# A change to a kernel

A Trainium2 kernel in raw Bass. Each change is traced through the code before it is run; then its result is given, and at the end why.

## The inputs

From the reference program:

~~~python
kernel_name = 'mk_cond_resid_d2_seqx_r4_4d42ba'
~~~

The reference program's inputs, by name, type and shape:

~~~text
x: float32 [32, 256, 256]
cond_1024: float32 [32, 256]
L0_cond_base_up: float32 [256, 256]
L0_cond_base_down: float32 [256, 256]
L0_cond_ln_gamma: float32 [256]
L0_cond_ln_beta: float32 [256]
L0_cond_W1: float32 [256, 256]
L0_cond_bias1: float32 [256]
L0_cond_W2: float32 [256, 8192]
L0_cond_bias2: float32 [8192]
L1_cond_W: float32 [256, 512]
L1_cond_b: float32 [256]
L1_cond_alpha: float32 [256]
~~~

## The kernel

This version passes the check below. Parts that the changes do not touch are left out, as marked.

~~~python
from contextlib import ExitStack
import concourse.bass as bass
from concourse import mybir
F32 = mybir.dt.float32
BF16 = mybir.dt.bfloat16
F16 = mybir.dt.float16
ACT = mybir.ActivationFunctionType
ALU = mybir.AluOpType
AX = mybir.AxisListType
P = 128
EPS = 1e-5
VARIANCE = 6
def build(nc, x, cond, base_up, base_down, gamma, beta, W1, bias1, W2, bias2, W, b, alpha, out):
    B, T, D = x.shape
    C = D // P
    R = W2.shape[1] // (4 * D)
    TB = 512 // B
    NBLK = T // TB
    TOK = B * TB
    BG = P // R
    G = B // BG
    HALF = TOK // 2
    TILE_B = P // TB
    TILES = TOK // P
    assert C == 2 and G == 2 and TILES == 4 and NBLK % 2 == 0 and NBLK >= 6
    with ExitStack() as ctx:
        def sb(name, shape, dt=F32):
            return ctx.enter_context(nc.sbuf_tensor(name, shape, dt))
        def bank(name):
            return ctx.enter_context(nc.psum_tensor(name, [P, 512], F32))
        def sem(name):
            return ctx.enter_context(nc.semaphore(name))
        pre_gate = [[bank(f"pre_gate{p}{m}") for m in range(C)] for p in range(2)]
        mlp = [bank(f"mlp{m}") for m in range(C)]
        rank_ps = bank("rank_ps")
        turn = bank("turn")
        ident = sb("ident", [P, P])
        mask = sb("mask", [P, TILE_B, TB])
        w_nat = sb("w_nat", [P, C, 2 * D])
        wT = sb("wT", [P, 2 * C, D])
        wh_rest = sb("wh_rest", [P, C, D])
        wh_part = sb("wh_part", [P, 3, C, D], BF16)
        down = sb("down", [P, C, D])
        up_nat = sb("up_nat", [P, C, D])
        upT = sb("upT", [P, C, D])
        ones_bf = sb("ones_bf", [P, TOK], BF16)
        b_rows = sb("b_rows", [P, D])
        b_rest = sb("b_rest", [P, D])
        b_hi = sb("b_hi", [P, D], BF16)
# ... lines 50 to 59 stand in the diff
        cond_sq = sb("cond_sq", [B, D])
        cond_n = sb("cond_n", [B, D])
        stat = sb("stat", [B, 8])
        cols = sb("cols", [P, 4, C])
        leak_col = sb("leak_col", [P, C])
        condT = sb("condT", [P, C, B])
        cT = sb("cT", [P, C, B])
        hidT0 = sb("hidT0", [P, C, B])
        x_nat = sb("x_nat", [P, 2, TILES, D])
        xT = sb("xT", [P, 2, C, TOK])
        u_sb = sb("u_sb", [P, G, 2, P])
        v_sb = sb("v_sb", [P, G, 2, P])
        hid = sb("hid", [P, C, TOK])
        zp = sb("zp", [P, 2, C, TB, B, 2])
        h_all = sb("h_all", [P, 2, C, TB, B])
        yT = sb("yT", [P, 2, C, TOK])
        y_nat = sb("y_nat", [P, 2, TILES, D])
        gl = sb("gl", [P, C, B, 2])
        pre = sb("pre", [P, C, B, 2])
        h_hi = sb("h_hi", [P, C, B], F16)
# ... lines 80 to 91 stand in the diff
        y_stored = [sem(f"y_stored{p}") for p in range(2)]
        x_turned, x_copied = sem("x_turned"), sem("x_copied")
        y_turned, y_copied = sem("y_turned"), sem("y_copied")
        u_made, u_masked = sem("u_made"), sem("u_masked")
        v_made, v_masked = sem("v_made"), sem("v_masked")
        mid_made, hid_made = sem("mid_made"), sem("hid_made")
        mlp_made, z_made = sem("mlp_made"), sem("z_made")
        y_made = sem("y_made")
        gate_in, gate_out = sem("gate_in"), sem("gate_out")
        pre_made = sem("pre_made")
        hi_made, h_made, lo_made = sem("hi_made"), sem("h_made"), sem("lo_made")
        leaked = sem("leaked")
        def wait(eng, s, value):
            if not isinstance(value, int) or value > 0:
                eng.wait_ge(s, value)
# ... lines 107 to 115 left out
                body(n, n % 2, n // 2, n + 2 < NBLK, n + 1 < NBLK, True)
        block = ctx.enter_context(nc.Block())
        @block.sync
        def _(sp):
            def load_x(n, p):
                for q in range(TILES):
                    sp.dma_start(x_nat[:, p, q, :],
                                 x[q * TILE_B:(q + 1) * TILE_B, bass.ds(n * TB, TB), :]
                                 ).then_inc(x_landed[p], 16)
            def store_y(n, p, half):
# ... lines 126 to 147 stand in the diff
                    load_x(n + 3, 1 - p)
                if back:
                    for half in range(2):
                        wait(sp, y_copied, 4 * (n - 1) + 2 * half + 2)
                        store_y(n - 1, 1 - p, half)
            sp.wait_ge(x_turned, 2)
            load_x(2, 0)
            each_block(sp, body, peeled=4)
            for half in range(2):
                sp.wait_ge(y_copied, 4 * (NBLK - 1) + 2 * half + 2)
                store_y(NBLK - 1, (NBLK - 1) % 2, half)
            for p in range(2):
# ... lines 160 to 173 stand in the diff
                               base=0, pattern=[[-1, P]], channel_multiplier=1).then_inc(s_ident, 1)
            pool.memset(mask[:, :, :], 1.0).then_inc(s_mask, 1)
            pool.wait_ge(s_mask, 1)
            for rows in (slice(0, P // 2), slice(P // 2, P)):
                pool.affine_select(out=mask[rows], in_=mask[rows], compare_op=ALU.is_ge, fill=0.0,
                                   base=0, pattern=[[-R, TILE_B], [0, TB]], channel_multiplier=1).then_inc(s_mask, 1)
            pool.wait_ge(s_mask, 3)
# ... lines 181 to 186 stand in the diff
                if half == 0:
                    pe.wait_ge(x_landed[p], landed(n, p))
                    wait(pe, x_copied, 4 * n)
                    wait(pe, y_copied, 4 * (n - 3))
                else:
                    pe.wait_ge(x_copied, 4 * n + 2)
                for c in range(C):
                    for q in range(2):
                        mm = pe.transpose(turn[:, (2 * c + q) * P:(2 * c + q + 1) * P],
                                          x_nat[:, p, 2 * half + q, c * P:(c + 1) * P], ident[:, :])
                mm.then_inc(x_turned, 1)
            def turn_y(n, p, half):
                pe.wait_ge(y_made, 4 * n + 2 * half + 2)
                if half == 0:
                    pe.wait_ge(x_copied, 4 * min(n + 4, NBLK) if isinstance(n, int) else 4 * (n + 4))
                else:
                    pe.wait_ge(y_copied, 4 * n + 2)
                for q in range(2):
                    for c in range(C):
                        t0 = (2 * half + q) * P
                        mm = pe.transpose(turn[:, (2 * q + c) * P:(2 * q + c + 1) * P],
                                          yT[:, p, c, t0:t0 + P], ident[:, :])
                mm.then_inc(y_turned, 1)
# ... lines 210 to 218 stand in the diff
                    mm.then_inc(made, 1)
# ... lines 220 to 249 stand in the diff
                base(upT, hid[:, :, :], m, k, halves)
            def up_adapter(n, m):
                pe.wait_ge(v_masked, 4 * (n + 1))
                for g in range(G):
                    mm = pe.matmul(mlp[m][:, g * HALF:(g + 1) * HALF], a1T[:, g, m * P:(m + 1) * P],
                                   v_sb[:, g, :, :].rearrange("p j t -> p (j t)"), start=False, stop=(g == G - 1), skip_group_check=True)
                mm.then_inc(mlp_made, 1)
            def gate_bias(n, p, m):
# ... lines 258 to 292 stand in the diff
                    project_hid(n + 1, 0)
                if mid and s == 1:
                    project_hid(n + 1, 1)
                    up_base(n + 1, 0, 0, (0,))
                if mid and s == 2:
                    up_base(n + 1, 0, 0, (1,))
                    up_base(n + 1, 0, 1)
                if front and s == 3:
                    turn_x(n + 2, p, 1)
                if mid and s == 3:
                    up_base(n + 1, 1, 0)
                if mid and s == 4:
                    up_base(n + 1, 1, 1)
                    gate_bias(n + 1, q, 0)
                if mid and s == 5:
                    up_adapter(n + 1, 0)
                    gate_bias(n + 1, q, 1)
                if mid and s == 6:
                    up_adapter(n + 1, 1)
                if front and s == 7:
                    project_x(n + 2, p, 0)
                    project_x(n + 2, p, 1)
                if back and s == 8:
                    turn_y(n - 1, q, 0)
                if front and s == 8:
                    down_base(n + 2, p, 0, 0)
                if front and s == 9:
                    down_base(n + 2, p, 0, 1)
                if front and s == 10:
                    down_adapter(n + 2, 0)
                    down_base(n + 2, p, 1, 0, (0,))
                if back and s == 11:
                    turn_y(n - 1, q, 1)
                if front and s == 11:
                    down_base(n + 2, p, 1, 0, (1,))
                    down_base(n + 2, p, 1, 1, (0,))
                if front and s == 12:
                    down_base(n + 2, p, 1, 1, (1,))
                    down_adapter(n + 2, 1)
                if mid and s == 13:
                    gate_z(n + 1, q, 0, 0)
                    gate_z(n + 1, q, 1, 0, (0,))
                if mid and s == 14:
                    gate_z(n + 1, q, 1, 0, (1,))
                    gate_z(n + 1, q, 0, 1, (0,))
                if mid and s == 15:
                    gate_z(n + 1, q, 0, 1, (1,))
                    gate_z(n + 1, q, 1, 1)
            def step(n, p, s):
                if not (isinstance(n, int) and n == 0 and s == 0):
                    done = 2 * (TB * n + s) - 2
                    for k in range(C):
                        pe.wait_ge(hi_made, done + k + 1)
                        for m in range(C):
                            for w in range(3):
                                pe.matmul(pre_gate[p][m][:, s * B:(s + 1) * B],
                                          wh_part[:, w, k, m * P:(m + 1) * P], h_hi[:, k, :],
                                          start=False, stop=False, skip_group_check=True)
                    for k in range(C):
                        pe.wait_ge(lo_made, done + k + 1)
                        for m in range(C):
                            for w in range(2):
                                mm = pe.matmul(pre_gate[p][m][:, s * B:(s + 1) * B],
                                               wh_part[:, w, k, m * P:(m + 1) * P], h_lo[:, k, :],
                                               start=False, stop=(k == C - 1 and w == 1),
                                               skip_group_check=True)
                            if k == C - 1:
                                mm.then_inc(gate_in, 1)
            def turned(dst, src, n_in=P):
                pe.transpose(dst, src, ident[0:n_in, 0:n_in]).then_inc(s_prep_pe, 1)
# ... lines 363 to 431 stand in the diff
                    side_work(s, n, p, front, mid, back)
            each_block(nc.tensor, body)
            turn_y(NBLK - 1, (NBLK - 1) % 2, 0)
            turn_y(NBLK - 1, (NBLK - 1) % 2, 1)
        @block.scalar
        def _(act):
            def copy_x(n, p, half, c):
                if c == 0:
                    act.wait_ge(x_turned, 2 * n + half + 1)
                    wait(act, z_made, 4 * (n - 1))
                act.activation(xT[:, p, c, half * HALF:(half + 1) * HALF],
                               turn[:, c * HALF:(c + 1) * HALF], ACT.Copy).then_inc(x_copied, 1)
            def copy_y(n, p, half, q):
                if q == 0:
                    act.wait_ge(y_turned, 2 * n + half + 1)
                    if half == 0:
# ... lines 448 to 458 stand in the diff
                for c in range(C):
                    act.wait_ge(gate_in, t2 + c + 1)
                    act.activation(gl[:, c, :, 0], pre_gate[p][c][:, s * B:(s + 1) * B],
                                   ACT.Tanh, scale=0.5).then_inc(gate_out, 1)
                for c in range(C):
                    act.wait_ge(pre_made, t2 + c + 1)
                    act.activation(h_hi[:, c, :], pre[:, c, :, 1], ACT.Tanh).then_inc(hi_made, 1)
                    act.activation(h_all[:, p, c, s, :], pre[:, c, :, 1], ACT.Tanh).then_inc(h_made, 1)
            def side_work(s, n, p, front, mid, back):
                q = 1 - p
                if front and s in (1, 2):
                    copy_x(n + 2, p, 0, s - 1)
                if front and s in (4, 5):
                    copy_x(n + 2, p, 1, s - 4)
                if back and s in (9, 10):
                    copy_y(n - 1, q, 0, s - 9)
                if front and s in (11, 12):
                    gelu_piece(n + 2, 0, s - 11)
                if back and s in (12, 13):
# ... lines 478 to 497 stand in the diff
                    step(n, p, s)
                    side_work(s, n, p, front, mid, back)
            each_block(nc.scalar, body)
            for half in range(2):
                for q in range(2):
                    copy_y(NBLK - 1, (NBLK - 1) % 2, half, q)
        @block.vector
        def _(dve):
            def mask_piece(n, made, masked, dst, g, j):
                if g == 0 and j == 0:
                    dve.wait_ge(made, n + 1)
                rows = slice(j * P // 2, (j + 1) * P // 2)
                dve.tensor_tensor(dst[rows, g, j, :], rank_ps[rows, g * P:(g + 1) * P],
                                  mask[rows, :, :].rearrange("p b s -> p (b s)"), ALU.mult).then_inc(masked, 1)
            def y_piece(n, p, g, c):
                if g == 0 and c == 0:
                    dve.wait_ge(h_made, 2 * TB * (n + 1))
                    wait(dve, y_turned, 2 * (n - 1))
                bs = slice(g * BG, (g + 1) * BG)
                dve.scalar_tensor_tensor(
                    yT[:, p, c, g * HALF:(g + 1) * HALF].rearrange("p (b s) -> p b s", b=BG),
                    zp[:, p, c, :, bs, 1].rearrange("p s b -> p b s"), 2.0,
                    h_all[:, p, c, :, bs].rearrange("p s b -> p b s"), ALU.mult, ALU.add).then_inc(y_made, 1)
            def z_piece(n, p, m, g):
                if g == 0:
                    dve.wait_ge(mlp_made, 2 * n + m + 1)
                    if m == 0:
                        wait(dve, y_made, 4 * (n - 1))
                c0 = g * HALF
                dve.scalar_tensor_tensor(
                    zp[:, p, m, :, g * BG:(g + 1) * BG, 1].rearrange("p s b -> p b s"),
                    mlp[m][:, c0:c0 + HALF].rearrange("p (b s) -> p b s", b=BG), 0.5,
                    xT[:, p, m, c0:c0 + HALF].rearrange("p (b s) -> p b s", b=BG),
                    ALU.mult, ALU.add).then_inc(z_made, 1)
            def leak_h(c, state, p, s):
                dve.scalar_tensor_tensor(gl[:, c, :, 1], state, leak_col[:, c:c + 1],
                                         zp[:, p, c, s, :, 1], ALU.mult, ALU.add).then_inc(leaked, 1)
            def step(n, p, s, front, mid, back):
                t = TB * n + s
                for c in range(C):
                    dve.wait_ge(gate_out, 2 * t + c + 1)
                    dve.wait_ge(leaked, 2 * t + c + 1)
                    dve.tensor_tensor_scan(pre[:, c, :, :].rearrange("p b j -> p (b j)"),
                                           zp[:, p, c, s, :, :].rearrange("p b j -> p (b j)"),
                                           gl[:, c, :, :].rearrange("p b j -> p (b j)"),
                                           0.0, ALU.mult, ALU.add).then_inc(pre_made, 1)
# ... lines 544 to 548 left out
                if not (isinstance(n, int) and t == T - 1):
                    if s == TB - 1:
                        dve.wait_ge(z_made, 4 * (n + 2))
                    for c in range(C):
                        leak_h(c, h_all[:, p, c, s, :], *((p, s + 1) if s < TB - 1 else (1 - p, 0)))
            def side_work(s, n, p, front, mid, back):
                q = 1 - p
                if back and s in (0, 1):
                    y_piece(n - 1, q, 0, s)
                if mid and s in (2, 3):
                    for j in range(2):
                        mask_piece(n + 1, v_made, v_masked, v_sb, s - 2, j)
                if back and s in (4, 5):
                    y_piece(n - 1, q, 1, s - 4)
                if mid and s in (6, 7):
                    z_piece(n + 1, q, 0, s - 6)
                if mid and s in (8, 9):
                    z_piece(n + 1, q, 1, s - 8)
            def late_side_work(s, n, p, front):
                if front and s in (8, 9):
                    for j in range(2):
                        mask_piece(n + 2, u_made, u_masked, u_sb, s - 8, j)
            chain = [0]
            def link(ins):
                chain[0] += 1
                ins.then_inc(s_dve, 1)
                dve.wait_ge(s_dve, chain[0])
            dve.memset(b_rows[:, :], 0.0).then_inc(s_zero, 1)
            dve.wait_ge(s_x0, 16)
            link(dve.tensor_reduce(stat[:, 0:1], cond_sb[:, :], AX.X, ALU.add))
            link(dve.tensor_scalar(stat[:, 1:2], stat[:, 0:1], 1.0 / D, None, ALU.mult))
            link(dve.tensor_scalar(cond_n[:, :], cond_sb[:, :], stat[:, 1:2], None, ALU.subtract))
            link(dve.tensor_tensor(cond_sq[:, :], cond_n[:, :], cond_n[:, :], ALU.mult))
            link(dve.tensor_reduce(stat[:, 5:6], cond_sq[:, :], AX.X, ALU.add))
            link(dve.tensor_scalar(stat[:, 2:3], stat[:, 5:6], 1.0 / D, EPS, ALU.mult, ALU.add))
            dve.wait_ge(s_act, 1)
            link(dve.reciprocal(stat[:, 4:5], stat[:, 3:4]))
# ... lines 586 to 607 stand in the diff
            link(dve.tensor_copy(wh_part[:, 1, :, :], wh_rest[:, :, :]))
            link(dve.tensor_tensor(wh_part[:, 2, :, :], wh_rest[:, :, :], wh_part[:, 1, :, :], ALU.subtract))
            link(dve.memset(b_part[:, :], 0.0))
            link(dve.tensor_copy(b_hi[:, :], b_rows[:, :]))
            link(dve.tensor_tensor(b_rest[:, :], b_rows[:, :], b_hi[:, :], ALU.subtract))
            link(dve.tensor_copy(b_mid[:, :], b_rest[:, :]))
# ... lines 614 to 651 stand in the diff
                    late_side_work(s, n, p, front)
            each_block(nc.vector, body)
            for g in range(G):
                for c in range(C):
                    y_piece(NBLK - 1, (NBLK - 1) % 2, g, c)
_INS = ["x", "cond_1024", "L0_cond_base_up", "L0_cond_base_down", "L0_cond_ln_gamma", "L0_cond_ln_beta",
        "L0_cond_W1", "L0_cond_bias1", "L0_cond_W2", "L0_cond_bias2", "L1_cond_W", "L1_cond_b",
        "L1_cond_alpha"]
def kernel(**inputs):
# ... lines 661 to 674 left out
~~~

## The check

Each version is built for the chip and then run in the instruction-level simulator with its race detector on. The run must end, and the outputs must be finite and agree with the reference within bounds. A version can fail by a data race, a semaphore race, a deadlock, NaN or inf, wrong values, a read of memory that it has not written, or a refusal by the build. The simulator fills memory that was never written with NaN and refuses most reads of bytes that still belong to an earlier tile.

## Change 1, to the kernel above

~~~diff
--- before.py
+++ after.py
@@ -50,10 +50,10 @@
         b_mid = sb("b_mid", [P, D], BF16)
         b_part = sb("b_part", [P, D], BF16)
         w1 = sb("w1", [P, C, D])
-        w2 = sb("w2", [P, C, 4, D * R])
-        bias2_sb = sb("bias2_sb", [P, D * R])
-        w_all = sb("w_all", [P, D * R])
-        adapt = sb("adapt", [P, 4, C, G, BG, R])
+        w2 = sb("w2", [P, 2, 2, C, 4, P * R // 2])
+        biasT = sb("biasT", [P, 4, C, R])
+        w_all = sb("w_all", [P, 2, P * R])
+        adapt = sb("adapt", [P, 4, C, B, R])
         a1T = sb("a1T", [P, G, D])
         b2T = sb("b2T", [P, G, D])
         cond_sb = sb("cond_sb", [B, D])
@@ -80,12 +80,15 @@
         h_lo = sb("h_lo", [P, C, B], F16)
         s_small, s_w, s_base, s_w1, s_bias2, s_x0 = (sem(n) for n in (
             "small_landed", "w_landed", "base_landed", "w1_landed", "bias2_landed", "cond_landed"))
-        s_w2 = [sem(f"w2_landed{j}") for j in range(4)]
+        s_w2 = [[sem(f"w2_landed{j}{k}") for k in range(C)] for j in range(4)]
         s_zero = sem("zeroed")
         s_ident, s_mask = sem("ident_ready"), sem("mask_ready")
         s_dve, s_act = sem("dve_chain"), sem("act_chain")
         s_prep_pe, s_prep_ev = sem("prep_matmul"), sem("prep_evacuated")
-        s_wgen, s_wev = sem("adapters_made"), sem("adapters_copied")
+        s_wgen, s_wcopy = sem("adapters_made"), sem("adapters_copied")
+        s_wturn, s_adapt = sem("adapters_turned"), sem("adapters_ready")
+        s_rows_ps, s_rows = sem("adapter_rows_turned"), sem("adapter_rows_ready")
+        s_pairs = sem("pairs_cleared")
         s_normed = sem("conditioning_normed")
         s_hid0 = sem("adapter_hidden_ready")
         x_landed = [sem(f"x_landed{p}") for p in range(2)]
@@ -126,22 +129,19 @@
                 for q in (2 * half, 2 * half + 1):
                     sp.dma_start(out[q * TILE_B:(q + 1) * TILE_B, bass.ds(n * TB, TB), :],
                                  y_nat[:, p, q, :]).then_inc(y_stored[p], 16)
+            def load_w2(stage, piece):
+                view = W2.rearrange("(k p) (t g j n) -> k t j p g n", p=P, t=2, g=4, j=2)
+                for k in range(C):
+                    sp.dma_start(w2[:, stage, piece, k, :, :], view[k, 1 - stage, piece]
+                                 ).then_inc(s_w2[2 * stage + piece][k], 16)
             sp.dma_start(cond_sb[:, :], cond).then_inc(s_x0, 16)
-            for i, v in enumerate((gamma, beta, bias1, alpha)):
-                sp.dma_start(cols[:, i, :], v.rearrange("(c p) -> p c", p=P),
-                             allow_slow_non_contiguous=True).then_inc(s_small, 16)
-            sp.wait_ge(s_zero, 1)
-            for i in range(3):
-                sp.dma_start(b_rows[32 * i:32 * i + 1, :], b.rearrange("(a d) -> a d", a=1)).then_inc(s_small, 16)
             sp.dma_start(w1[:, :, :], W1.rearrange("(c p) n -> p c n", p=P)).then_inc(s_w1, 16)
-            w2_v = W2.rearrange("(c p) (q n) -> p c q n", p=P, q=4)
-            for j in range(4):
-                for c in range(C):
-                    sp.dma_start(w2[:, c, :, j * 512:(j + 1) * 512],
-                                 w2_v[:, c, :, j * 512:(j + 1) * 512]).then_inc(s_w2[j], 16)
-                if j == 1:
-                    load_x(0, 0)
+            load_x(0, 0)
+            load_w2(0, 0)
+            load_w2(0, 1)
             load_x(1, 1)
+            load_w2(1, 0)
+            load_w2(1, 1)
             def body(n, p, i, front, mid, back):
                 if not isinstance(n, int) or n + 3 < NBLK:
                     sp.wait_ge(x_turned, 2 * (n + 2))
@@ -160,14 +160,9 @@
                 sp.wait_ge(y_stored[p], 16 * TILES * NBLK // 2)
         @block.gpsimd
         def _(pool):
-            for c in range(C):
-                pool.dma_start(w_nat[:, c, :], W[c * P:(c + 1) * P, :]).then_inc(s_w, 16)
+            pool.dma_start(w_nat[:, :, :], W.rearrange("(c p) n -> p c n", p=P)).then_inc(s_w, 16)
+            pool.dma_start(up_nat[:, :, :], base_up.rearrange("(c p) n -> p c n", p=P)).then_inc(s_base, 16)
             pool.dma_start(down[:, :, :], base_down.rearrange("(c p) n -> p c n", p=P)).then_inc(s_base, 16)
-            pool.dma_start(up_nat[:, :, :], base_up.rearrange("(c p) n -> p c n", p=P)).then_inc(s_base, 16)
-            bias2_v = bias2.rearrange("(q o n) -> q o n", q=4, o=1)
-            for q in range(4):
-                pool.dma_start(bias2_sb[q * B:(q + 1) * B, :],
-                               bias2_v[q].broadcast_to([B, D * R])).then_inc(s_bias2, 16)
             pool.memset(ident[:, :], 0.0).then_inc(s_ident, 1)
             pool.wait_ge(s_ident, 1)
             pool.affine_select(out=ident[:, :], in_=ident[:, :], compare_op=ALU.not_equal, fill=1.0,
@@ -181,6 +176,8 @@
             for rows in (slice(0, P // 2), slice(P // 2, P)):
                 pool.affine_select(out=mask[rows], in_=mask[rows], compare_op=ALU.is_ge, fill=0.0,
                                    base=R - 1, pattern=[[R, TILE_B], [0, TB]], channel_multiplier=-1).then_inc(s_mask, 1)
+            pool.wait_ge(s_mask, 5)
+            pool.memset(zp[:, :, :, :, :, 0].rearrange("p a c s b -> p (a c s b)"), 0.0).then_inc(s_pairs, 1)
         @block.tensor
         def _(pe):
             def turn_x(n, p, half):
@@ -210,9 +207,9 @@
             def project(q, src, g, made):
                 for k in range(C):
                     for j in range(2):
-                        t0 = (2 * g + j) * P
+                        t0, b0 = (2 * g + j) * P, (2 * g + j) * TILE_B
                         mm = pe.matmul(rank_ps[j * P // 2:(j + 1) * P // 2, g * P:(g + 1) * P],
-                                       adapt[:, q, k, g, j * TILE_B:(j + 1) * TILE_B, :]
+                                       adapt[:, q, k, b0:b0 + TILE_B, :]
                                        .rearrange("p b r -> p (b r)"),
                                        src[:, k, t0:t0 + P], start=(k == 0), stop=(k == C - 1))
                 if g == G - 1:
@@ -220,30 +217,31 @@
             def project_x(n, p, g):
                 if g == 0:
                     pe.wait_ge(x_copied, 4 * (n + 1))
-                    wait(pe, v_masked, 4 * n)
+                    if not (isinstance(n, int) and n == 1):
+                        wait(pe, v_masked, 4 * n)
                 project(2, xT[:, p, :, :], g, u_made)
             def project_hid(n, g):
                 if g == 0:
                     pe.wait_ge(u_masked, 4 * (n + 1))
                     pe.wait_ge(hid_made, 4 * (n + 1))
                 project(1, hid[:, :, :], g, v_made)
-            def base(weights, src, m, k, halves):
+            def base(weights, src, m, k, halves, banks=mlp):
                 if len(halves) == 2:
-                    pe.matmul(mlp[m][:, :], weights[:, k, m * P:(m + 1) * P], src[:, k, :],
+                    pe.matmul(banks[m][:, :], weights[:, k, m * P:(m + 1) * P], src[:, k, :],
                               start=(k == 0), stop=False, skip_group_check=True)
                 else:
                     c0 = halves[0] * HALF
-                    pe.matmul(mlp[m][:, c0:c0 + HALF], weights[:, k, m * P:(m + 1) * P],
+                    pe.matmul(banks[m][:, c0:c0 + HALF], weights[:, k, m * P:(m + 1) * P],
                               src[:, k, c0:c0 + HALF], start=(k == 0 and c0 == 0), stop=False,
                               skip_group_check=True)
-            def down_base(n, p, m, k, halves=(0, 1)):
-                if k == 0 and 0 in halves:
+            def down_base(n, p, m, k, halves=(0, 1), banks=mlp):
+                if k == 0 and 0 in halves and banks is mlp:
                     wait(pe, z_made, 4 * (n - 1) + 2 * (m + 1))
-                base(down, xT[:, p, :, :], m, k, halves)
-            def down_adapter(n, m):
+                base(down, xT[:, p, :, :], m, k, halves, banks)
+            def down_adapter(n, m, banks=mlp):
                 pe.wait_ge(u_masked, 4 * (n + 1))
                 for g in range(G):
-                    mm = pe.matmul(mlp[m][:, g * HALF:(g + 1) * HALF], b2T[:, g, m * P:(m + 1) * P],
+                    mm = pe.matmul(banks[m][:, g * HALF:(g + 1) * HALF], b2T[:, g, m * P:(m + 1) * P],
                                    u_sb[:, g, :, :].rearrange("p j t -> p (j t)"), start=False, stop=(g == G - 1), skip_group_check=True)
                 mm.then_inc(mid_made, 1)
             def up_base(n, m, k, halves=(0, 1)):
@@ -258,35 +256,16 @@
                 wait(pe, gate_out, 2 * TB * (n - 1))
                 pe.matmul(pre_gate[p][m][:, :], b_part[:, m * P:(m + 1) * P], ones_bf[:, :],
                           start=True, stop=False, skip_group_check=True)
-            def gate_z(n, p, m, k, halves=(0, 1)):
+            def gate_z(n, p, m, k, halves=(0, 1), stop=False):
                 pe.wait_ge(z_made, 4 * n + 2 * (k + 1))
                 s0, s1 = halves[0] * TB // 2, (halves[-1] + 1) * TB // 2
-                pe.matmul(pre_gate[p][m][:, s0 * B:s1 * B], wT[:, C + k, m * P:(m + 1) * P],
-                          zp[:, p, k, s0:s1, :, 1].rearrange("p s b -> p (s b)"),
-                          start=False, stop=False, skip_group_check=True)
-            def first_half(n, p):
-                turn_x(n, p, 0)
-                turn_x(n, p, 1)
-                for g in range(G):
-                    project_x(n, p, g)
-                for m in range(C):
-                    for k in range(C):
-                        down_base(n, p, m, k)
-                    down_adapter(n, m)
-            def second_half(n, p):
-                for g in range(G):
-                    project_hid(n, g)
-                for m in range(C):
-                    for k in range(C):
-                        up_base(n, m, k)
-                    up_adapter(n, m)
-                for m in range(C):
-                    gate_bias(n, p, m)
-                for k in range(C):
-                    for m in range(C):
-                        gate_z(n, p, m, k)
+                return pe.matmul(pre_gate[p][m][:, s0 * B:s1 * B], wT[:, C + k, m * P:(m + 1) * P],
+                                 zp[:, p, k, s0:s1, :, 1].rearrange("p s b -> p (s b)"),
+                                 start=False, stop=stop, skip_group_check=True)
             def side_work(s, n, p, front, mid, back):
                 q = 1 - p
+                if not back and s in (0, 1, 2, 3):
+                    gate_z(0, 0, s % 2, s // 2, (1,))
                 if front and s == 0:
                     turn_x(n + 2, p, 0)
                 if mid and s == 0:
@@ -363,69 +342,104 @@
             pe.wait_ge(s_ident, 2)
             pe.wait_ge(s_normed, 1)
             for c in range(C):
-                turned(turn[:, c * B:(c + 1) * B], cond_sb[:, c * P:(c + 1) * P], B)
+                turned(rank_ps[:, c * B:(c + 1) * B], cond_sb[:, c * P:(c + 1) * P], B)
             for c in range(C):
-                turned(turn[:, (C + c) * B:(C + c + 1) * B], cond_n[:, c * P:(c + 1) * P], B)
+                turned(rank_ps[:, (C + c) * B:(C + c + 1) * B], cond_n[:, c * P:(c + 1) * P], B)
+            pe.wait_ge(s_w, 16)
+            for i in range(2 * C):
+                for j in range(C):
+                    c0 = ((i % 2) * C + j) * P
+                    mm = pe.transpose(pre_gate[1][i // 2][:, c0:c0 + P],
+                                      w_nat[:, j, i * P:(i + 1) * P], ident[:, :])
+                if i % 2:
+                    mm.then_inc(s_prep_pe, 1)
             pe.wait_ge(s_w1, 16)
             pe.wait_ge(s_prep_ev, 1)
             for m in range(C):
                 for k in range(C):
-                    mm = pe.matmul(mlp[0][:, m * B:(m + 1) * B], w1[:, k, m * P:(m + 1) * P], cT[:, k, :],
+                    mm = pe.matmul(mlp[1][:, m * B:(m + 1) * B], w1[:, k, m * P:(m + 1) * P], cT[:, k, :],
                                    start=(k == 0), stop=(k == C - 1))
             mm.then_inc(s_prep_pe, 1)
-            pe.wait_ge(s_w, 16 * C)
-            for i in range(2 * C):
-                bnk = (mlp[1], rank_ps)[i // 2]
-                for j in range(C):
-                    c0 = ((i % 2) * C + j) * P
-                    mm = pe.transpose(bnk[:, c0:c0 + P], w_nat[:, j, i * P:(i + 1) * P], ident[:, :])
-                if i % 2:
-                    mm.then_inc(s_prep_pe, 1)
+            turn_x(0, 0, 0)
             pe.wait_ge(s_base, 32)
-            pe.wait_ge(s_prep_ev, 1)
             for i in range(C):
                 for j in range(C):
-                    mm = pe.transpose(turn[:, (i * C + j) * P:(i * C + j + 1) * P],
+                    mm = pe.transpose(mlp[0][:, (i * C + j) * P:(i * C + j + 1) * P],
                                       up_nat[:, j, i * P:(i + 1) * P], ident[:, :])
             mm.then_inc(s_prep_pe, 1)
-            pe.wait_ge(s_hid0, 1)
-            pe.wait_ge(s_prep_ev, 3)
-            wbank = [mlp[0], mlp[1], rank_ps, pre_gate[0][0]]
-            for j in range(4):
-                pe.wait_ge(s_w2[j], 16 * C)
+            turn_x(0, 0, 1)
+            def make_adapters(stage, piece):
                 for k in range(C):
-                    for q in range(4):
-                        mm = pe.matmul(wbank[j][q * B:(q + 1) * B, :], hidT0[:, k, :],
-                                       w2[:, k, q, j * 512:(j + 1) * 512],
-                                       start=(k == 0), stop=(k == C - 1), tile_position=(0, q * B))
+                    pe.wait_ge(s_w2[2 * stage + piece][k], 16)
+                    for g in range(4):
+                        mm = pe.matmul(pre_gate[0][piece][g * B:(g + 1) * B, :], hidT0[:, k, :],
+                                       w2[:, stage, piece, k, g, :],
+                                       start=(k == 0), stop=(k == C - 1), tile_position=(0, g * B))
                 mm.then_inc(s_wgen, 1)
-            tb = [turn, pre_gate[0][1], pre_gate[1][0], pre_gate[1][1]]
-            pe.wait_ge(s_prep_ev, 4)
-            for c in range(C):
-                pe.wait_ge(s_wev, 2 * (c + 1))
-                wv = w_all[:, :].rearrange("p (d r) -> p d r", r=R)
+            def turn_adapters(stage, banks):
+                pe.wait_ge(s_wcopy, 4 * (stage + 1))
+                wv = w_all[:, stage, :].rearrange("p (d r) -> p d r", r=R)
                 for rh in range(2):
                     for r in range(4):
-                        mm = pe.transpose(tb[2 * c + rh][:, r * P:(r + 1) * P],
-                                          wv[:, c * P:(c + 1) * P, 4 * rh + r], ident[:, :])
-                    mm.then_inc(s_wgen, 1)
-            pe.wait_ge(s_wev, 4 + 16)
-            for i, (q, bnk) in enumerate(((0, mlp[0]), (3, mlp[1]))):
+                        mm = pe.transpose(banks[rh][:, r * P:(r + 1) * P], wv[:, :, 4 * rh + r], ident[:, :])
+                    mm.then_inc(s_wturn, 1)
+            def turn_rows(stage, q, bnk):
+                pe.wait_ge(s_adapt, 2 * (stage + 1))
                 for g in range(G):
                     for c in range(C):
                         c0 = (g * C + c) * P
                         mm = pe.transpose(bnk[:, c0:c0 + P],
-                                          adapt[:, q, c, g, :, :].rearrange("p b r -> p (b r)"), ident[:, :])
-                mm.then_inc(s_wgen, 1)
-            pe.wait_ge(s_wev, 4 + 16 + 2)
-            first_half(0, 0)
-            second_half(0, 0)
+                                          adapt[:, q, c, g * BG:(g + 1) * BG, :].rearrange("p b r -> p (b r)"),
+                                          ident[:, :])
+                mm.then_inc(s_rows_ps, 1)
+            pe.wait_ge(s_hid0, 1)
+            make_adapters(0, 0)
+            pe.wait_ge(s_prep_ev, 4)
+            pe.wait_ge(x_copied, 4)
             for m in range(C):
                 for k in range(C):
-                    mm = pe.matmul(pre_gate[0][m][:, 0:B], wT[:, k, m * P:(m + 1) * P], condT[:, k, :],
-                                   start=False, stop=(k == C - 1), skip_group_check=True)
-                mm.then_inc(gate_in, 1)
-            first_half(1, 1)
+                    down_base(0, 0, m, k)
+            turn_x(1, 1, 0)
+            make_adapters(0, 1)
+            turn_adapters(0, pre_gate[1])
+            turn_x(1, 1, 1)
+            turn_rows(0, 3, pre_gate[0][0])
+            for g in range(G):
+                project_x(0, 0, g)
+            pe.wait_ge(s_rows, 1)
+            for m in range(C):
+                down_adapter(0, m)
+            for g in range(G):
+                project_x(1, 1, g)
+            for m in range(C):
+                for k in range(C):
+                    down_base(1, 1, m, k, banks=pre_gate[1])
+                down_adapter(1, m, banks=pre_gate[1])
+            make_adapters(1, 0)
+            pe.wait_ge(hid_made, 4)
+            for m in range(C):
+                for k in range(C):
+                    up_base(0, m, k)
+            make_adapters(1, 1)
+            turn_adapters(1, (turn, rank_ps))
+            pe.wait_ge(s_adapt, 4)
+            for g in range(G):
+                project_hid(0, g)
+            turn_rows(1, 0, pre_gate[0][1])
+            pe.wait_ge(s_rows, 2)
+            for m in range(C):
+                up_adapter(0, m)
+            for m in range(C):
+                gate_bias(0, 0, m)
+            for m in range(C):
+                for k in range(C):
+                    pe.matmul(pre_gate[0][m][:, 0:B], wT[:, k, m * P:(m + 1) * P], condT[:, k, :],
+                              start=False, stop=False, skip_group_check=True)
+            for k in range(C):
+                for m in range(C):
+                    mm = gate_z(0, 0, m, k, (0,), stop=(k == C - 1))
+                    if k == C - 1:
+                        mm.then_inc(gate_in, 1)
             def body(n, p, i, front, mid, back):
                 for s in range(TB):
                     step(n, p, s)
@@ -448,11 +462,11 @@
                         wait(act, y_stored[p], 8 * TILES * (n - p))
                 act.activation(y_nat[:, p, 2 * half + q, :], turn[:, q * D:(q + 1) * D],
                                ACT.Copy).then_inc(y_copied, 1)
-            def gelu_piece(n, m, half):
+            def gelu_piece(n, m, half, banks=mlp):
                 if half == 0:
                     act.wait_ge(mid_made, 2 * n + m + 1)
                 c0 = half * HALF
-                act.activation(hid[:, m, c0:c0 + HALF], mlp[m][:, c0:c0 + HALF],
+                act.activation(hid[:, m, c0:c0 + HALF], banks[m][:, c0:c0 + HALF],
                                ACT.Gelu).then_inc(hid_made, 1)
             def step(n, p, s):
                 t2 = 2 * (TB * n + s)
@@ -478,20 +492,45 @@
                     copy_y(n - 1, q, 1, s - 12)
                 if front and s in (13, 14):
                     gelu_piece(n + 2, 1, s - 13)
+            for i, v in enumerate((gamma, beta, bias1, alpha)):
+                nc.scalar.dma_start(cols[:, i, :], v.rearrange("(c p) -> p c", p=P),
+                                    allow_slow_non_contiguous=True).then_inc(s_small, 16)
+            act.wait_ge(s_zero, 1)
+            for i in range(3):
+                nc.scalar.dma_start(b_rows[32 * i:32 * i + 1, :],
+                                    b.rearrange("(a d) -> a d", a=1)).then_inc(s_small, 16)
+            nc.scalar.dma_start(biasT[:, :, :, :], bias2.rearrange("(q c p r) -> p q c r", q=4, c=C, p=P)
+                                ).then_inc(s_bias2, 16)
             act.wait_ge(s_dve, VARIANCE)
             act.activation(stat[:, 3:4], stat[:, 2:3], ACT.Sqrt).then_inc(s_act, 1)
-            act.wait_ge(s_prep_pe, 5)
-            for m in range(C):
-                last = act.activation(hidT0[:, m, :], mlp[0][:, m * B:(m + 1) * B], ACT.Gelu,
+            act.wait_ge(s_prep_pe, 7)
+            act.wait_ge(s_small, 16 * 7)
+            for m in range(C):
+                last = act.activation(hidT0[:, m, :], mlp[1][:, m * B:(m + 1) * B], ACT.Gelu,
                                       bias=cols[:, 2, m:m + 1])
             last.then_inc(s_hid0, 1)
-            for n in range(2):
+            def copy_adapters(stage, piece):
+                act.wait_ge(s_wgen, 2 * stage + piece + 1)
+                act.activation(w_all[:, stage, piece * 512:piece * 512 + 256], pre_gate[0][piece][:, 0:256],
+                               ACT.Copy).then_inc(s_wcopy, 1)
+            for half in range(2):
+                for c in range(C):
+                    copy_x(0, 0, half, c)
+            copy_adapters(0, 0)
+            for c in range(C):
+                copy_x(1, 1, 0, c)
+            copy_adapters(0, 1)
+            for c in range(C):
+                copy_x(1, 1, 1, c)
+            for m in range(C):
                 for half in range(2):
-                    for c in range(C):
-                        copy_x(n, n, half, c)
-                for m in range(C):
-                    for half in range(2):
-                        gelu_piece(n, m, half)
+                    gelu_piece(0, m, half)
+            copy_adapters(1, 0)
+            copy_adapters(1, 1)
+            act.wait_ge(v_made, 1)
+            for m in range(C):
+                for half in range(2):
+                    gelu_piece(1, m, half, pre_gate[1])
             def body(n, p, i, front, mid, back):
                 wait(act, y_made, 4 * (n - 1))
                 for s in range(TB):
@@ -586,22 +625,21 @@
             dve.tensor_scalar(cond_n[:, :], cond_n[:, :], stat[:, 4:5], None, ALU.mult).then_inc(s_normed, 1)
             dve.wait_ge(s_small, 16 * 7)
             dve.wait_ge(s_prep_pe, 4)
-            dve.tensor_copy(condT[:, :, :].rearrange("p c b -> p (c b)"), turn[:, 0:C * B])
+            dve.tensor_copy(condT[:, :, :].rearrange("p c b -> p (c b)"), rank_ps[:, 0:C * B])
             for c in range(C):
-                last = dve.tensor_scalar(cT[:, c, :], turn[:, (C + c) * B:(C + c + 1) * B],
+                last = dve.tensor_scalar(cT[:, c, :], rank_ps[:, (C + c) * B:(C + c + 1) * B],
                                          cols[:, 0, c:c + 1], cols[:, 1, c:c + 1], ALU.mult, ALU.add)
             last.then_inc(s_prep_ev, 1)
             link(dve.memset(ones_bf[:, :], 1.0))
             link(dve.memset(u_sb[:, :, :, :].rearrange("p g j t -> p (g j t)"), 0.0))
             link(dve.memset(v_sb[:, :, :, :].rearrange("p g j t -> p (g j t)"), 0.0))
-            link(dve.memset(zp[:, :, :, :, :, :].rearrange("p a c s b j -> p (a c s b j)"), 0.0))
             link(dve.tensor_scalar(leak_col[:, :], cols[:, 3, :], -1.0, 1.0, ALU.mult, ALU.add))
-            dve.wait_ge(s_prep_pe, 7)
-            dve.tensor_copy(wT[:, 0:C, :].rearrange("p c n -> p (c n)"), mlp[1][:, :]).then_inc(s_prep_ev, 1)
-            dve.tensor_scalar(wT[:, C:2 * C, :].rearrange("p c n -> p (c n)"), rank_ps[:, :], 2.0, None,
+            dve.wait_ge(s_prep_pe, 6)
+            dve.tensor_copy(wT[:, 0:C, :].rearrange("p c n -> p (c n)"), pre_gate[1][0][:, :]).then_inc(s_prep_ev, 1)
+            dve.tensor_scalar(wT[:, C:2 * C, :].rearrange("p c n -> p (c n)"), pre_gate[1][1][:, :], 2.0, None,
                               ALU.mult).then_inc(s_prep_ev, 1)
             dve.wait_ge(s_prep_pe, 8)
-            dve.tensor_copy(upT[:, :, :].rearrange("p c n -> p (c n)"), turn[:, :]).then_inc(s_prep_ev, 1)
+            dve.tensor_copy(upT[:, :, :].rearrange("p c n -> p (c n)"), mlp[0][:, :]).then_inc(s_prep_ev, 1)
             dve.wait_ge(s_prep_ev, 2)
             link(dve.tensor_copy(wh_part[:, 0, :, :], wT[:, 0:C, :]))
             link(dve.tensor_tensor(wh_rest[:, :, :], wT[:, 0:C, :], wh_part[:, 0, :, :], ALU.subtract))
@@ -614,38 +652,47 @@
             link(dve.tensor_copy(b_part[0:1, :], b_hi[0:1, :]))
             link(dve.tensor_copy(b_part[32:33, :], b_mid[32:33, :]))
             link(dve.tensor_tensor(b_part[64:65, :], b_rest[64:65, :], b_mid[64:65, :], ALU.subtract))
-            dve.wait_ge(s_bias2, 16 * 4)
-            wbank = [mlp[0], mlp[1], rank_ps, pre_gate[0][0]]
-            for j in range(4):
-                dve.wait_ge(s_wgen, j + 1)
-                dve.tensor_tensor(w_all[:, j * 512:(j + 1) * 512], wbank[j][:, :],
-                                  bias2_sb[:, j * 512:(j + 1) * 512], ALU.add).then_inc(s_wev, 1)
-            tb = [turn, pre_gate[0][1], pre_gate[1][0], pre_gate[1][1]]
-            for c in range(C):
+            def copy_adapters(stage, piece):
+                dve.wait_ge(s_wgen, 2 * stage + piece + 1)
+                dve.tensor_copy(w_all[:, stage, piece * 512 + 256:(piece + 1) * 512],
+                                pre_gate[0][piece][:, 256:512]).then_inc(s_wcopy, 1)
+            def add_bias2(stage, banks):
+                q0 = 2 - 2 * stage
                 for rh in range(2):
-                    dve.wait_ge(s_wgen, 5 + 2 * c + rh)
-                    for q in range(4):
-                        src = tb[2 * c + rh][:, :].rearrange("p (r q g b) -> p q r g b", r=4, q=4, g=G)[:, q]
-                        dst = adapt[:, q, c, :, :, 4 * rh:4 * rh + 4].rearrange("p g b r -> p r g b")
-                        dve.tensor_copy(dst, src).then_inc(s_wev, 1)
-            for i, (dst, bnk) in enumerate(((a1T, mlp[0]), (b2T, mlp[1]))):
-                dve.wait_ge(s_wgen, 9 + i)
-                dve.tensor_copy(dst[:, :, :].rearrange("p g n -> p (g n)"), bnk[:, :]).then_inc(s_wev, 1)
+                    dve.wait_ge(s_wturn, 2 * stage + rh + 1)
+                    r0 = 4 * rh
+                    dve.tensor_tensor(
+                        adapt[:, q0:q0 + 2, :, :, r0:r0 + 4].rearrange("p q c b r -> p (q c) b r"),
+                        banks[rh][:, :].rearrange("p (r e b) -> p e b r", r=4, b=B),
+                        biasT[:, q0:q0 + 2, :, r0:r0 + 4].rearrange("p q c (o r) -> p (q c) o r", o=1)
+                        .broadcast_to([P, 2 * C, B, 4]), ALU.add).then_inc(s_adapt, 1)
+            def copy_rows(stage, dst, bnk):
+                dve.wait_ge(s_rows_ps, stage + 1)
+                dve.tensor_copy(dst[:, :, :].rearrange("p g n -> p (g n)"), bnk[:, :]).then_inc(s_rows, 1)
+            copy_adapters(0, 0)
+            copy_adapters(0, 1)
+            dve.wait_ge(s_bias2, 16)
+            add_bias2(0, pre_gate[1])
+            copy_rows(0, b2T, pre_gate[0][0])
             dve.wait_ge(s_mask, 5)
             for n in range(2):
                 for g in range(G):
                     for j in range(2):
                         mask_piece(n, u_made, u_masked, u_sb, g, j)
-                if n == 0:
-                    for g in range(G):
-                        for j in range(2):
-                            mask_piece(n, v_made, v_masked, v_sb, g, j)
-                    for m in range(C):
-                        for g in range(G):
-                            z_piece(n, n, m, g)
-                    dve.wait_ge(z_made, 4)
-                    for c in range(C):
-                        leak_h(c, condT[:, c, :], 0, 0)
+            copy_adapters(1, 0)
+            copy_adapters(1, 1)
+            add_bias2(1, (turn, rank_ps))
+            for g in range(G):
+                for j in range(2):
+                    mask_piece(0, v_made, v_masked, v_sb, g, j)
+            copy_rows(1, a1T, pre_gate[0][1])
+            for m in range(C):
+                for g in range(G):
+                    z_piece(0, 0, m, g)
+            dve.wait_ge(s_pairs, 1)
+            dve.wait_ge(z_made, 4)
+            for c in range(C):
+                leak_h(c, condT[:, c, :], 0, 0)
             def body(n, p, i, front, mid, back):
                 for s in range(TB):
                     step(n, p, s, front, mid, back)
~~~

### Trace

1. Hunks in order.
- Buffers: w2 becomes [P,2,2,C,4,512], bias2_sb becomes biasT [P,4,C,R], w_all becomes [P,2,1024], adapt becomes [P,4,C,B,R].
- Semaphores: s_w2 is 4x2; s_wcopy, s_wturn, s_adapt, s_rows_ps, s_rows and s_pairs are new.
- SP: w2 loads by stage and piece; small loads leave this queue.
- Pool: one W load, base loads reordered, memset of zp[..., 0] with s_pairs.
- PE helpers: `banks` argument, project_x skips a wait for n == 1, gate_z returns its matmul, the second half of gate_z(0) moves into side_work.
- PE prologue: new banks for conditioning, W, hidden, up and adapters; the block-1 down path uses pre_gate[1].
- ACT: small loads, copy_adapters on columns 0:256, new gelu order.
- DVE: new sources, copy_adapters on columns 256:512, add_bias2, copy_rows, reordered pieces.

2. Sizes. D=256 and w_all had four 512-column pieces, so R=8, BG=16, B=32, TB=16, TOK=512. The old w2 took 2*4*2048*4 = 65536 bytes and the new one takes 2*2*2*4*512*4 = 65536. bias2_sb (8192 bytes) becomes 256 bytes. Space closes.

3. W2 layout. Columns are q*2048+d*8+r. In `(t g j n)`, t is q//2, g is 2*(q%2)+c, and j selects 64 values of d. Stage 0 loads t=1, which is q=2,3. Output rows are g*32+b, and w_all columns are d_local*8+r. Transposes give column r*128+g*32+b, and add_bias2 reads `p (r e b)` with e=(q,c) and q0=2. The adapt and biasT strides merge over (q c): 512/256 and 16/8. The tensor_tensor has three free dimensions and one PSUM input, which fits its three 3-D patterns. Values close.

4. Preparation counts. s_prep_pe reaches 4 (turned), 5 and 6 (W), 7 (hidden), 8 (up). DVE waits 4, 6, 8 and ACT waits 7. s_prep_ev is 1 for cT, 2 and 3 for wT, 4 for upT. mlp[1] is reused only after `pe.wait_ge(s_hid0, 1)`, and mlp[0] and pre_gate[1] only after s_prep_ev 4. ACT issues the small loads after s_zero 1, which is DVE's first instruction, so there is no cycle.

5. Does stage 0 deadlock? PE makes x_turned 1; ACT waits s_prep_pe 7, then copies; x_copied 2 releases turn_x(0,0,1). x_copied 4 releases down_base. copy_adapters(0,0) needs s_wgen 1, already issued. turn_x(1,1,0) raises x_turned to 3 before ACT needs it. s_wcopy 4 is two increments from each engine; stage 1 needs s_wgen 3, which follows PE's wait for 4, so no other increment meets that wait. Closed.

6. Reuse of banks. turn_rows(0,3) writes pre_gate[0][0] after s_wcopy 4. project_x(1) overwrites rank_ps after down_adapter(0) waited u_masked 4, so its skipped v_masked wait matters little. down_base(1) enters pre_gate[1] after s_adapt 2. turn_adapters(1) takes turn and rank_ps after x_copied 8 and u_masked 8. project_hid(0) follows s_adapt 4. gelu(1) overwrites hid after v_made 1, which follows the reads by up_base(0) and project_hid(0). gate_bias(1) restarts pre_gate[1] after project_hid(1) waited hid_made 8. These close.

7. zp column 0 comes from Pool, and `dve.wait_ge(s_pairs, 1)` precedes leak_h and every scan. Column 1 comes from z_piece. No unwritten read appears.

8. Do the two copy_adapters overlap on a bank? ACT: `act.wait_ge(s_wgen, 2 * stage + piece + 1)`, then reads `pre_gate[0][piece][:, 0:256]`. DVE waits for the same value and reads `pre_gate[0][piece][:, 256:512]`. Both are 128 partitions of one 2 KiB bank. For stage 1 piece 1 both wait s_wgen 4. Neither waits for the other; s_wcopy is awaited only by PE. The Trainium skill's PSUM page says ScalarE and VectorE reads of one bank and quadrant collide even at disjoint columns, reads against reads included. Nothing orders these, and a common release at s_wgen 4 makes overlap likely: ACT has finished the block-0 gelu and its piece 0 copy, and DVE its piece 0 copy.

9. Is the deferred gate_z ordered against ACT? The prologue ends with k=1, m=0 raising gate_in to 1 and m=1 raising it to 2. Body n=0, s=0 skips step's matmuls, and side_work issues `gate_z(0, 0, s % 2, s // 2, (1,))`, writing pre_gate[0][0] columns 256:512. Its only wait is z_made 2, already met. ACT, released by gate_in 1, reads pre_gate[0][0][:, 0:32]. No gate_out wait separates them. The bytes differ; the bank and quadrants do not.

10. At s=1, step's last matmul for m=1 raises gate_in to 4, and the next PE instructions include the write of pre_gate[0][1] columns 256:512, while ACT reads columns 32:64 of that bank for c=1. Between them may stand only `mid` work such as project_hid(1,1), depending on its place in side_work; the diff puts the gate_z first. So a 256-column write starts directly at the release of ACT's reads. In the steady loop, by contrast, step's next writes wait hi_made, which follows both tanh reads on the FIFO ACT queue, and gate_z(n+1) goes to the other parity. This is a PE-write against ACT-read pair that no semaphore orders.

11. Values of the deferred halves: they fill columns of s=8..15 by s=3, before step 8; start=False adds to the gate_bias value. This rests on `back` being false only for n=0; the deciding definition is left out. The arithmetic closes.

12. Weighing. Data flow, counts and layout hold, and no byte is read and written without order. What remains are bank conflicts: ACT against DVE reads in copy_adapters, met first, and PE writes against ACT reads at n=0, s=0..3. Both overlap in unordered engines on one bank and quadrant. If the detector judges only bytes, the version would pass; judged by bank, it should fail as a data race in the adapter copies or at the first recurrent steps. The forecast is the bank conflict, with real doubt about the detector's granularity.

Verdict before the run: it fails with a data race (chance of passing: 49 in 100).

### Result

The version failed with a data race.

~~~text
PsumBankConflict: PSUM bank conflict (core 0): DVE READ(pre_gate00) and the earlier Activation READ(pre_gate00) both use PSUM bank 0, partitions 0-31, and nothing orders them: the earlier instruction is Activation instruction #16 and engine DVE is only synchronized with Activation instructions through #13.
Prior Instruction I-3428 : ACT Activation wait:S[adapters_made]>=1 out=[dt.float32@w_all_set:[[2048, 128], [1, 256]]] in=[dt.float32@pre_gate00_set:[[512, 128], [1, 256]], 0, 1, 0] func=ActivationFunctionType.Copy  update:S[adapters_copied]++1
Current Instruction I-4888 : DVE TensorCopy wait:S[adapters_made]>=1 out=[dt.float32@w_all_set+256:[[2048, 128], [1, 256]]] in=[dt.float32@pre_gate00_set+256:[[512, 128], [1, 256]]]  update:S[adapters_copied]++1
~~~

## Trying a fix

Step 8 found it: Activation I-3428 and DVE I-4888, both released by `adapters_made` 1, read `pre_gate00`, partitions 0-31, columns 0:256 and 256:512. Splitting `copy_adapters` by partition halves separates their quadrants. Steps 9 and 10 name the same slip; each deferred `gate_z` needs a matching `gate_out` wait.

~~~diff
--- before.py
+++ after.py
@@ -266,4 +266,5 @@
                 q = 1 - p
                 if not back and s in (0, 1, 2, 3):
+                    pe.wait_ge(gate_out, 2 * s + s % 2 + 1)
                     gate_z(0, 0, s % 2, s // 2, (1,))
                 if front and s == 0:
@@ -512,5 +513,5 @@
             def copy_adapters(stage, piece):
                 act.wait_ge(s_wgen, 2 * stage + piece + 1)
-                act.activation(w_all[:, stage, piece * 512:piece * 512 + 256], pre_gate[0][piece][:, 0:256],
+                act.activation(w_all[0:P // 2, stage, piece * 512:(piece + 1) * 512], pre_gate[0][piece][0:P // 2, :],
                                ACT.Copy).then_inc(s_wcopy, 1)
             for half in range(2):
@@ -655,6 +656,6 @@
             def copy_adapters(stage, piece):
                 dve.wait_ge(s_wgen, 2 * stage + piece + 1)
-                dve.tensor_copy(w_all[:, stage, piece * 512 + 256:(piece + 1) * 512],
-                                pre_gate[0][piece][:, 256:512]).then_inc(s_wcopy, 1)
+                dve.tensor_copy(w_all[P // 2:P, stage, piece * 512:(piece + 1) * 512],
+                                pre_gate[0][piece][P // 2:P, :]).then_inc(s_wcopy, 1)
             def add_bias2(stage, banks):
                 q0 = 2 - 2 * stage
~~~

Activation now reads quadrants 0 and 1 and DVE quadrants 2 and 3; together they still write all of `w_all`, and `s_wcopy` keeps its counts. The `gate_out` waits of 1, 4, 5 and 8 each cover the tanh read of the bank about to be written, and the matching `gate_in` increments come earlier, so no cycle forms. The remaining risk is another bank conflict behind these, or `back` being false beyond block 0; both look unlikely. Chance of passing: 84 in 100.

The patched version passed the check.

The pass confirms that the patched version has no conflict in the adapter copies: ACT and DVE read different quadrants, which cures the fault (not run on a chip). Both engines still copy each bank and `s_wcopy` keeps its counts. The `gate_out` waits give up the overlap of the deferred `gate_z` writes with ACT's reads of the same bank. No run tested that hunk alone, so its need is read from the code. No other printed place needs mending.

## Why change 1 failed

The deciding rule is in the Trainium skill's PSUM page: two engines may not use one bank and quadrant at once, even for reads of disjoint columns. The earlier kernel let DVE alone evacuate the adapter banks, and it issued all of block 0's `gate_z` matmuls before the first `gate_in` increment released ACT's reads.

On trn2 the same page reports a collision error and mostly wrong data for overlapping ScalarE and VectorE reads, so on a chip the two copies can return wrong data when they overlap in time (not run).

The trace in hindsight. Step 8 decided it, with the right pair of copies and the right rule. It dwelt on stage 1, piece 1; the message names stage 0, piece 0. Step 4 is false in "ACT issues the small loads after s_zero 1": the four `cols` loads come before `act.wait_ge(s_zero, 1)`, and only the `b_rows` and `biasT` loads follow it. The results settle step 12's doubt: the detector judges by bank and partitions, since the patched version passes with both engines reading one bank in different quadrants. Steps 9 and 10 name a second conflict, PE writes in `gate_z` beside ACT's tanh reads. The failing run stopped before it, and the patched version orders it by `gate_out` waits of 1, 4, 5 and 8, so no run shows it. Step 11 rested on the left-out definition of `back`.

To carry over. When a PSUM evacuation is split between ScalarE and VectorE, check that each engine has its own bank or quadrant, or that a semaphore orders the two reads; disjoint columns of one bank do not separate them. The same holds for a TensorE write beside a read by either engine.
